# A change to a kernel

A Trainium2 kernel in Tile for eight cores. Each change is traced through the code before it is run; then its result is given, and at the end why.

## The inputs

From the reference program:

~~~python
kernel_name = 'mk_macaron_d1_jaxref_r2_1cf9a4'
~~~

The reference program's inputs, by name, type and shape, before any split over the cores:

~~~text
L0_attn_x: bfloat16 [4, 2048, 512]
L0_attn_ln_w: bfloat16 [512]
L0_attn_ln_b: bfloat16 [512]
L0_attn_W_in: bfloat16 [2048, 512]
L0_attn_W_conv: bfloat16 [1024, 4]
L0_attn_b_conv: bfloat16 [1024]
L0_attn_W_xproj: bfloat16 [64, 1024]
L0_attn_W_dt: bfloat16 [1024, 32]
L0_attn_b_dt: bfloat16 [1024]
L0_attn_A_log: bfloat16 [1024, 16]
L0_attn_D_skip: bfloat16 [1024]
L0_attn_W_out: bfloat16 [512, 1024]
L0_ffn_W_r: bfloat16 [512, 512]
L0_ffn_W_k: bfloat16 [512, 512]
L0_ffn_W_v: bfloat16 [512, 512]
L0_ffn_mu_r: bfloat16 [512]
L0_ffn_mu_k: bfloat16 [512]
~~~

## The kernel

This version passes the check below. Parts that the changes do not touch are left out, as marked.

~~~python
import numpy as np
import concourse.bass as bass
from concourse import mybir
from concourse.libnrt import (
    PhysicalAddress,
    get_dma_mask_from_physical,
    logical_to_physical_core_id,
)
BF = mybir.dt.bfloat16
F32 = mybir.dt.float32
ALU = mybir.AluOpType
ACT = mybir.ActivationFunctionType
POOL = mybir.EngineType.Pool
SP = mybir.EngineType.SP
P = 128
L = 2048
D = 512
TS = [512, 512, 512, 512]
NCH = len(TS)
OFF = [sum(TS[:c]) for c in range(NCH)]
TM = max(TS)
HM = TM // 2
N = 16
EPS = 1e-5
GRP = 4
NG = N // GRP
def input_shard_spec():
    b = ("core_a", "core_b")
    return {
        "L0_attn_x": (b, None, None),
        "L0_attn_W_conv": ("hbm", None),
        "L0_attn_b_conv": ("hbm",),
        "L0_attn_W_xproj": (None, "hbm"),
        "L0_attn_W_dt": ("hbm", None),
        "L0_attn_b_dt": ("hbm",),
        "L0_attn_A_log": ("hbm", None),
        "L0_attn_D_skip": ("hbm",),
    }
def _narrow(mask, n):
    out = 0
    for i in range(16):
        if mask >> i & 1 and n:
            out |= 1 << i
            n -= 1
    return out
def _phys(logical):
    return logical_to_physical_core_id(logical)
class Arm:
    def __init__(self, arm):
        self.arm = arm
        self.rank = arm.logical % 8
        self.base = arm.logical - self.rank
        self.h = self.rank % 2
        self.b = self.rank // 2
    def phys(self, rank):
        return PhysicalAddress.from_phys(_phys(self.base + rank), node_id=self.arm.node_id_4)
    def mask(self, src, dst, n):
        s, d = _phys(self.base + src), _phys(self.base + dst)
        if s == d:
            return _narrow(0xFFFF, n)
        return _narrow(get_dma_mask_from_physical(s, d), n)
    def dst(self, rank, n):
        pa = self.phys(rank)
        return dict(pid=pa.pnc, routing_id=pa.rid, dma_engine_mask=self.mask(self.rank, rank, n))
def kernel(tc, ins, outs):
    nc = tc.nc
    from contextlib import ExitStack
    with ExitStack() as st:
        K(tc, nc, ins, outs, st).run()
DG = (P + 1) * GRP
NE = 8
AHEAD_A = 5
AHEAD_X = 3
LAG = 6
class K:
    def __init__(self, tc, nc, ins, outs, st):
        self.tc, self.nc, self.ins, self.out, self.st = tc, nc, ins, outs[0], st
        self.x1r, self.fr, self.xts = {}, {}, {}
    def run(self):
        tc, nc, st = self.tc, self.nc, self.st
        self.W = st.enter_context(tc.tile_pool(name="w", bufs=1))
        self.S = st.enter_context(tc.tile_pool(name="s", bufs=2))
        self.PS = st.enter_context(tc.tile_pool(name="ps", bufs=2, space=bass.MemoryType.PSUM))
        self.DR = st.enter_context(tc.tile_pool(name="dr", bufs=2, space=bass.MemoryType.DRAM))
        W = self.W
        self.xn_all = [W.tile([P, 2, 4 * HM], BF, name=f"xn_all{c}") for c in range(2)]
        self.dbl_in = [W.tile([P, TM // P, 64], F32, name=f"dbl_in{c}") for c in range(3)]
        self.y_all = [W.tile([P, 2, 4 * HM], BF, name=f"y_all{c}") for c in range(2)]
        self.halo_in = [W.tile([P, 4], BF, name=f"halo_in{c}") for c in range(NCH + 1)]
        self.obuf = self.DR.tile([8, NCH, P, HM // P, D], BF, name="obuf", bufs=1)
        nc.gpsimd.memset(self.halo_in[0][:], 0.0)
        shared = [t[:] for t in self.xn_all + self.dbl_in + self.y_all + self.halo_in]
        shared.append(self.obuf[:])
        with tc.collective(replica_groups=[list(range(8))], shared_outs=shared, sems=5 * NCH + 2) as cc:
            self.cc = cc
            with tc.manual_schedule():
                self.body()
    def sem(self, kind, c):
        return self.cc.sems["xdyho".index(kind) * NCH + c]
    def late_sem(self, kind):
        return self.cc.sems[5 * NCH + "yo".index(kind)]
    def wk(self, shape, dtype, name="wk"):
        return self.PS.tile(shape, dtype, name=name, tag="wk", bufs=3)
    def setup(self):
        nc, W, S, ins = self.nc, self.W, self.S, self.ins
# ... lines 106 to 110 left out
        hx = S.tile([P, D], BF, name="hx", tag="th_b", bufs=2)
        nc.sync.dma_start(out=hx[0:1, :], in_=x[0][TS[0] // 2 - 1:TS[0] // 2, :])
        hy = S.tile([P, D], BF, name="hy", tag="u", bufs=2)
        def nat(src, shape, eng):
            t = S.tile(shape, BF, name="nat", tag="hh", bufs=4)
            eng.dma_start(out=t[:], in_=src)
            return t
        def sq(key):
            return ins[key][:].rearrange("(j p) c -> p j c", p=P)
        def raw(name, key, n, eng):
            t = W.tile([P, n], BF, name=name + "_b")
            eng.dma_start(out=t[:], in_=ins[key][:].rearrange("(k p) -> p k", p=P))
            return t
        muk_b = raw("muk", "L0_ffn_mu_k", 4, nc.scalar)
        mur_b = raw("mur", "L0_ffn_mu_r", 4, nc.scalar)
        natk = nat(sq("L0_ffn_W_k"), [P, 4, D], nc.scalar)
        natr = nat(sq("L0_ffn_W_r"), [P, 4, D], nc.sync)
        tab = np.zeros((8, P, 1), np.float32)
        for r in range(8):
            tab[r, :, 0] = r % 2
        tab = nc.inline_tensor(tab, name="half_masks")
        hm = W.tile([P, 1], F32, name="hm")
        nc.sync.dma_start(out=hm[:], in_=tab[bass.ds(pid, 1)].squeeze(0))
        natv = nat(sq("L0_ffn_W_v"), [P, 4, D], nc.sync)
        def src_in(z):
            return ins["L0_attn_W_in"][bass.ds(h * D + z * 2 * D, D), :].rearrange("(j p) c -> p j c", p=P)
        nat0 = nat(src_in(0), [P, 4, D], nc.sync)
        for c in range(1, NCH):
            nc.sync.dma_start(out=hy[c - 1:c, :], in_=x[0][bass.ds(h * (TS[c] // 2) + OFF[c] - 1, 1), :])
        ident32 = S.tile([P, P], F32, name="ident32", bufs=1, tag="x2")
# ... lines 141 to 143 left out
        self.ident = W.tile([P, P], BF, name="ident")
        nc.gpsimd.tensor_copy(self.ident[:], ident32[:])
        self.state = W.tile([P, 4, N], F32, name="state")
        nc.gpsimd.memset(self.state[:], 0.0)
        self.mhalf = W.tile([P, 2], F32, name="mhalf")
        nc.gpsimd.memset(self.mhalf[:], -0.5)
        self.junk = W.tile([P, 1], F32, name="junk")
        self.carry = W.tile([P, 4, 3], BF, name="carry")
        nc.gpsimd.memset(self.carry[:], 0.0)
        def f32(src, n, name):
            t = W.tile([P, n], F32, name=name)
            nc.vector.tensor_copy(t[:], src[:])
            return t
        def one_minus(src, name):
            t = W.tile([P, 4], F32, name=name)
            nc.vector.tensor_scalar(out=t[:], in0=src[:], scalar1=-1.0, scalar2=1.0, op0=ALU.mult, op1=ALU.add)
            return t
        muk = f32(muk_b, 4, "muk")
# ... lines 162 to 172 left out
        wcb = W.tile([P, 4, 4], BF, name="wcb")
        nc.gpsimd.dma_start(out=wcb[:], in_=ins["L0_attn_W_conv"][:].rearrange("(k p) j -> p k j", p=P))
        bconv_b = raw("bconv", "L0_attn_b_conv", 4, nc.gpsimd)
        natx = S.tile([P, D], BF, name="natx", tag="u", bufs=2)
        nc.gpsimd.dma_start(out=natx[0:64, :], in_=ins["L0_attn_W_xproj"][:])
        natd = W.tile([P, 4, 32], BF, name="natd")
        nc.gpsimd.dma_start(out=natd[:], in_=ins["L0_attn_W_dt"][:].rearrange("(k p) r -> p k r", p=P))
        alb = W.tile([P, 4, N], BF, name="alb")
# ... lines 181 to 196 left out
        def transpose_in(natt, emit):
            for k in range(4):
                ps = self.wk([P, 4 * P], BF)
                for j in range(4):
                    nc.tensor.transpose(out=ps[:, j * P:(j + 1) * P], in_=natt[:, j, k * P:(k + 1) * P],
                                        identity=self.ident[:])
                emit(k, ps)
        self.wrm, self.wrp, self.wkm, self.wkp, self.wv = (
            W.tile([P, 4, D], BF, name=n) for n in ("wrm", "wrp", "wkm", "wkp", "wv"))
        def two(dm, dp, m, m1):
            def emit(k, ps):
                evac(dm[:, k, :], ps[:], m[:, k:k + 1], "a")
                evac(dp[:, k, :], ps[:], m1[:, k:k + 1], "v")
            return emit
# ... lines 211 to 213 left out
        self.halo = W.tile([P, 4, NCH], BF, name="halo")
        def to_halo(xb, n, c):
            ps = self.wk([P, 4, 8], BF)
            for k in range(4):
                nc.tensor.transpose(out=ps[:, k, 0:n], in_=xb[:, k * P:(k + 1) * P], identity=self.ident[:n, :n])
            nc.vector.tensor_copy(self.halo[:, :, c:c + n], ps[:, :, 0:n])
# ... lines 220 to 222 left out
        self.xnT0 = S.tile([P, 4, HM + 1], BF, name="xnT", tag="xnT_f", bufs=1)
# ... lines 224 to 228 left out
        self.win = W.tile([P, 4, 2, D], BF, name="win")
        self.bin = W.tile([P, 2, 4], F32, name="bin")
        def rest():
# ... lines 232 to 244 left out
            self.A = W.tile([P, 4, N], F32, name="A")
# ... lines 246 to 250 left out
        def project(z, natt, lnw, wait=True):
            bps = self.PS.tile([P, 4], F32, name="bps", tag="yp", bufs=1)
            for k in range(4):
                ps = self.wk([P, 4 * P], BF)
                for j in range(4):
                    nc.tensor.transpose(out=ps[:, j * P:(j + 1) * P], in_=natt[:, j, k * P:(k + 1) * P],
                                        identity=self.ident[:])
                raw_t = S.tile([P, D], BF, name="raww", tag="th_b", bufs=2)
                nc.vector.tensor_copy(raw_t[:], ps[:])
                nc.scalar.activation(self.win[:, k, z, :], ps[:], ACT.Identity, scale=lnw[:, k:k + 1])
                def bias(k=k, raw_t=raw_t, bps=bps, z=z):
                    for j in range(4):
                        nc.tensor.matmul(bps[:, j:j + 1], raw_t[:, j * P:(j + 1) * P], lnb_b[:, k:k + 1],
                                         start=(k == 0 and j == 0), stop=(k == 3), skip_group_check=True)
                    if k == 3:
                        nc.vector.tensor_copy(self.bin[:, z, :], bps[:])
                if wait:
                    yield
                bias()
        def rest_of():
            wc = f32(wcb[:].rearrange("p k j -> p (k j)"), 16, "wc")
            self.bconv = f32(bconv_b, 4, "bconv")
            self.convd = W.tile([P, 4, 4, P], BF, name="convd")
            for k in range(4):
                for j in range(4):
                    nc.vector.tensor_scalar(out=self.convd[:, k, j, :], in0=self.ident[:],
                                            scalar1=wc[:, 4 * k + j:4 * k + j + 1],
                                            scalar2=1.0, op0=ALU.mult, op1=ALU.mult)
            self.wx = W.tile([P, 4, 64], BF, name="wx")
            ps = self.wk([P, 4, 64], BF)
            for k in range(4):
                nc.tensor.transpose(out=ps[:, k, :], in_=natx[0:64, k * P:(k + 1) * P], identity=self.ident[:64, :64])
            nc.vector.tensor_copy(self.wx[:], ps[:])
            self.wdt = W.tile([32, 4, P], BF, name="wdt")
            ps = self.wk([32, 4, P], BF)
            for k in range(4):
                nc.tensor.transpose(out=ps[:, k, :], in_=natd[:, k, :], identity=self.ident[:])
            nc.vector.tensor_copy(self.wdt[:], ps[:])
            self.warm(8)
            nc.vector.tensor_scalar(out=self.A[:], in0=self.A[:], scalar1=-1.0, scalar2=None, op0=ALU.mult)
            self.bdt = f32(bdt_b, 4, "bdt")
            dsk = f32(dsk_b, 4, "dsk")
            self.dskd = W.tile([P, 4, P], BF, name="dskd")
            for k in range(4):
                nc.vector.tensor_scalar(out=self.dskd[:, k, :], in0=self.ident[:], scalar1=dsk[:, k:k + 1],
                                        scalar2=1.0, op0=ALU.mult, op1=ALU.mult)
            yield
        self.sent = self.ffn_done = self.swapped = False
        return rest()
    def norm_rows(self, hy, to_halo):
        for xb in self.norm(hy[0:NCH - 1, :], "_b", NCH - 1, True):
            yield
        to_halo(xb, NCH - 1, 1)
    def preload(self, func):
        self.nc.scalar.activation(self.junk[:], self.mhalf[:, 0:1], func)
    def late(self):
        nc, W, S = self.nc, self.W, self.S
        self.wout = W.tile([P, 2, 4, D], BF, name="wout")
        ts = []
        for o in range(2):
            off = self.h * D if o == 0 else (1 - self.h) * D
            t = S.tile([P, 4, D], BF, name="nat", tag=("y", "x2")[o], bufs=1)
# ... lines 313 to 315 left out
        zero = S.tile([P, DG], BF, name="zero", tag="th_b", bufs=2)
        nc.gpsimd.memset(zero[:], 0.0)
        self.dz = [self.DR.tile([NG * TM // P, P * DG], BF, name=f"dz{i}", bufs=1) for i in range(2)]
# ... lines 319 to 323 left out
        for o in range(2):
            for k in range(4):
                ps = self.wk([P, D], BF)
                for j in range(4):
                    nc.tensor.transpose(out=ps[:, j * P:(j + 1) * P], in_=ts[o][:, j, k * P:(k + 1) * P],
                                        identity=self.ident[:])
                nc.scalar.copy(out=self.wout[:, o, k, :], in_=ps[:])
                yield
    def load_x(self, c):
        nc, H = self.nc, TS[c] // 2
        xt = self.S.tile([P, HM // P, D], BF, name="xt", tag="xt", bufs=1)
        src = self.ins["L0_attn_x"][0][bass.ds(self.h * H + OFF[c], H), :].rearrange("(i p) d -> p i d", p=P)
        nc.sync.dma_start(out=xt[:, 0:H // P, :], in_=src)
        self.xts[c] = xt
    def stats(self, a, who, p=P):
        nc = self.nc
        bs = self.S.tile([P, 6], F32, name="bs", tag="bs" + who, bufs=2)
        mv = self.S.tile([P, 2], F32, name="mv", tag="mv" + who, bufs=3)
        nc.vector.bn_stats(out=bs[:p, :], in_=a)
        nc.vector.bn_aggr(out=mv[:p, :], in_=bs[:p, :])
        return mv
    def norm(self, a, who, p=P, fast=False):
        nc = self.nc
        mv = self.stats(a, who, p)
        r = self.S.tile([P, 3], F32, name="rr", tag="rr" + who, bufs=2)
# ... lines 349 to 352 left out
        xb = self.S.tile([P, D], BF, name="xb", tag="xb" + who, bufs=2)
# ... lines 354 to 358 left out
            nc.vector.tensor_scalar(out=xb[:p, :], in0=a, scalar1=mv[:p, 0:1], scalar2=r[:p, 0:1],
                                    op0=ALU.subtract, op1=ALU.mult)
        else:
            nc.scalar.activation(xb[:p, :], a, ACT.Identity, scale=r[:p, 0:1], bias=r[:p, 2:3])
        yield xb[:p, :]
    def to_channels(self, src, i, dst):
        nc = self.nc
        ps = self.wk([P, 4, P], BF)
        for k in range(4):
            nc.tensor.transpose(out=ps[:, k, :], in_=src[:, k * P:(k + 1) * P], identity=self.ident[:])
        nc.scalar.copy(out=dst[:, :, i * P:(i + 1) * P], in_=ps[:])
    def ffn(self, xnT, H, fast, emit, who):
        nc, S = self.nc, self.S
        nb, mg = H // P, 512 // H
        ka = S.tile([P, 4, HM], BF, name="ka", tag="ka" + who, bufs=1)
        krs = []
        def square(m, kr):
            eng = nc.vector if fast else nc.gpsimd
            eng.tensor_tensor(out=ka[:, m:m + mg, :H], in0=kr, in1=kr, op=ALU.mult)
        for m2 in range(0, 4, mg):
            ps = self.wk([P, mg, H], F32)
            for mi in range(mg):
                m = m2 + mi
                for k in range(4):
                    nc.tensor.matmul(ps[:, mi, :], self.wkm[:, k, m * P:(m + 1) * P], xnT[:, k, 1:H + 1],
                                     start=(k == 0), stop=False)
                for k in range(4):
                    nc.tensor.matmul(ps[:, mi, :], self.wkp[:, k, m * P:(m + 1) * P], xnT[:, k, 0:H],
                                     start=False, stop=(k == 3))
                if mi % (mg // 2) == mg // 2 - 1 and mi < mg - 1:
                    yield "hold"
            kr = S.tile([P, mg * H], BF, name="kr", tag="kr" + who, bufs=1)
            kr = kr[:].rearrange("p (m t) -> p m t", m=mg)
            nc.scalar.activation(kr, ps[:], ACT.Relu)
            yield
            square(m2, kr)
        ths = []
        for i in range(nb):
            ps = self.wk([P, D], F32)
            for k in range(4):
                nc.tensor.matmul(ps[:], xnT[:, k, 1 + i * P:1 + (i + 1) * P], self.wrm[:, k, :],
                                 start=(k == 0), stop=False)
            yield "hold"
            for k in range(4):
                nc.tensor.matmul(ps[:], xnT[:, k, i * P:(i + 1) * P], self.wrp[:, k, :], start=False, stop=(k == 3))
            th = S.tile([P, D], BF, name="th", tag="th" + who, bufs=2)
            nc.scalar.activation(th[:], ps[:], ACT.Tanh, scale=0.5)
            ths.append(th)
            yield
        def block(i):
            ps = self.wk([P, D], F32)
            for k in range(4):
                nc.tensor.matmul(ps[:], ka[:, k, i * P:(i + 1) * P], self.wv[:, k, :], start=(k == 0), stop=(k == 3))
            yield "hold"
            if not fast:
                for _ in range(4):
                    yield "hold"
            g = S.tile([P, D], F32, name="g", tag="g" + who, bufs=2 if who == "_f" else 1)
            nc.vector.scalar_tensor_tensor(out=g[:], in0=ths[i][:], scalar=1.0, in1=ps[:], op0=ALU.add, op1=ALU.mult)
            yield
            yield from emit(i, g)
        self.ffn_done = True
        yield from self.stagger([block(i) for i in range(nb)], 1 if fast else 3)
    def stagger(self, gens, gap):
        live, step = [], 0
        while gens or live:
            if gens and step % gap == 0:
                live.append(gens.pop(0))
            said = []
            for g in list(live):
# ... lines 429 to 431 left out
                else:
                    said.append(w)
            if said or gens:
                yield "hold" if "hold" in said else None
            step += 1
    def front(self, c, fast=False):
        nc, S, tc, cc = self.nc, self.S, self.tc, self.cc
        T = TS[c]
        H, nb, nt = T // 2, T // 2 // P, T // P
        eng = nc.vector if fast else nc.gpsimd
        xt = self.xts[c]
        def start(i):
            norm = self.norm(xt[:, i, :], "_f")
            next(norm)
            yield
            next(norm)
            for _ in range(5):
                yield
            xb = next(norm)
            yield
            self.to_channels(xb, i, xnT[:, :, 1:])
            yield
        if c == 0:
            xnT = self.xnT0
        else:
            xnT = S.tile([P, 4, HM + 1], BF, name="xnT", tag="xnT_f", bufs=1)
            nc.scalar.copy(out=xnT[:, :, 0:1], in_=self.halo[:, :, c:c + 1])
            yield from self.stagger([start(i) for i in range(nb)], 1)
        x1r = S.tile([P, HM // P, D], BF, name="x1r", tag="x1r", bufs=3)
        self.x1r[c] = x1r
        xs_flat = S.tile([P, 4 * HM], BF, name="xs_own", tag="xs_own", bufs=1)[:, :4 * H]
        xs_own = xs_flat.rearrange("p (k t) -> p k t", k=4)
        def emit(i, g):
# ... lines 465 to 470 left out
            sc = S.tile([P, 8], F32, name="sc", tag="sc", bufs=2)
            xb = S.tile([P, D], BF, name="xb", tag="xb_f", bufs=2)
            ts, pool = eng.tensor_scalar, nc.gpsimd
            def power(o, i_):
                pool.tensor_tensor(out=sc[:, o:o + 1], in0=sc[:, i_:i_ + 1], in1=self.mhalf[:, 0:1], op=ALU.pow)
# ... lines 476 to 498 left out
            self.to_channels(xb, i, xs_own)
            nc.scalar.activation(x1r[:, i, :], g[:], ACT.Identity, scale=sc[:, 4:5], bias=sc[:, 5:6])
            yield
        yield from self.ffn(xnT, H, fast, emit, "_f")
        if c + 1 < NCH:
            self.load_x(c + 1)
        yield
        xf = self.xn_all[c % 2][:, :, :4 * H]
        xa = xf.rearrange("p f (k t) -> p f k t", k=4)
        for arm in tc.SwitchCoreId([POOL], n=128):
            a = Arm(arm)
# ... lines 510 to 512 left out
        if fast:
            self.preload(ACT.Silu)
            self.sent = True
        for _ in range(5):
            yield
        xs = S.tile([P, 4, TM + 3], BF, name="xs", tag="xs", bufs=1)
        xc, zs, de, uT = [], [], [], []
        nc.scalar.copy(out=xs[:, :, 0:3], in_=self.carry[:])
        for m in range(4):
            ps = self.wk([P, 2, H], F32)
            for k in range(4):
                nc.tensor.matmul(ps[:], self.win[:, k, 0, m * P:(m + 1) * P], xa[:, :, k, :],
                                 start=(k == 0), stop=(k == 3))
            nc.scalar.activation(xs[:, m, 3:3 + T].rearrange("p (f t) -> p f t", f=2), ps[:], ACT.Identity,
                                 bias=self.bin[:, 0, m:m + 1])
            yield
        nc.scalar.copy(out=self.carry[:], in_=xs[:, :, T:T + 3])
        def batch(mm, act):
            pss = []
            yield "want"
            for m in range(4):
# ... lines 534 to 536 left out
                ps = self.wk([P, T], F32)
                mm(m, ps)
                pss.append(ps)
                if m < 2:
                    yield "lock"
            for m in range(1, 4):
                act(m, pss[m])
            yield
        def conv(m, ps):
            for j in range(4):
                nc.tensor.matmul(ps[:], self.convd[:, m, j, :], xs[:, m, j:j + T], start=(j == 0), stop=(j == 3))
        def silu_x(m, ps):
            t = S.tile([P, TM], BF, name="xc", tag="xc", bufs=6)
            nc.scalar.activation(t[:, :T], ps[:], ACT.Silu, bias=self.bconv[:, m:m + 1])
            xc.append(t[:, :T])
        yield from batch(conv, silu_x)
        ps = self.wk([P, nt, 64], F32)
        for tb in range(nt):
            for k in range(4):
                nc.tensor.matmul(ps[:, tb, :], xc[k][:, tb * P:(tb + 1) * P], self.wx[:, k, :],
                                 start=(k == 0), stop=(k == 3))
        mine = S.tile([P, TM // P, 64], F32, name="mine", tag="u", bufs=2)[:, :nt]
        nc.scalar.copy(out=mine, in_=ps[:])
        yield
        yield
        di = self.dbl_in[c % 3][:, :nt]
        for arm in tc.SwitchCoreId([POOL], n=128):
            a = Arm(arm)
            cc.remote_dma(di, mine, remote_sem=self.sem("d", c), **a.dst(a.rank ^ 1, NE))
        cc.wait_inc(self.sem("d", c), NE, acquire=[di])
        def zin(m, ps):
            for k in range(4):
                nc.tensor.matmul(ps[:].rearrange("p (f t) -> p f t", f=2), self.win[:, k, 1, m * P:(m + 1) * P],
                                 xa[:, :, k, :], start=(k == 0), stop=(k == 3))
        def silu_z(m, ps):
            t = S.tile([P, TM], BF, name="zs", tag="zs", bufs=6)
            nc.scalar.activation(t[:, :T], ps[:], ACT.Silu, bias=self.bin[:, 1, m:m + 1])
            zs.append(t[:, :T])
        if fast:
            self.preload(ACT.Softplus)
        else:
            yield from batch(zin, silu_z)
        yield
        dbl = S.tile([P, TM // P, 64], BF, name="dbl", tag="dbl", bufs=2)
        nc.vector.tensor_tensor(out=dbl[:, :nt], in0=mine, in1=di, op=ALU.add)
        yield
        ps = self.wk([64, nt, P], BF)
        for tb in range(nt):
            nc.tensor.transpose(out=ps[:, tb, :], in_=dbl[:, tb, :], identity=self.ident[:])
        dT = S.tile([P, TM], BF, name="dT", tag="kr_f", bufs=1)[0:64]
        nc.scalar.copy(out=dT[:, :T], in_=ps[:].rearrange("r b t -> r (b t)"))
        cd = self.DR.tile([N, TM], BF, name="cd", bufs=2)
        nc.sync.dma_start(out=cd[:, :T], in_=dT[48:64, :T])
        bd, cr = [], []
        if c > 0:
            dz = self.dz[c % 2]
            for tb in range(nt):
                nc.sync.dma_start(out=dz[:].rearrange("(g b) (t s) -> t b g s", g=NG, s=DG)[:, tb, :, 0:GRP],
                                  in_=dbl[:, tb, 32:48].rearrange("p (g n) -> p g n", n=GRP))
        def bc(g):
            t = S.tile([P, TM * GRP], BF, name="bd", tag="bd", bufs=5)
            if c == 0:
                t = t[:].rearrange("p (b n t) -> p b n t", n=GRP, t=P)
                for tb in range(nt):
                    nc.gpsimd.affine_select(
                        out=t[:, tb],
                        in_=dbl[:, tb, 32 + g * GRP:32 + (g + 1) * GRP].unsqueeze(2).to_broadcast([P, GRP, P]),
                        pattern=[[0, GRP], [-1, P]], compare_op=ALU.is_equal, fill=0.0, base=0, channel_multiplier=1)
                t = t.rearrange("p b n t -> p b t n")
            else:
                nb4 = TM // P
                t = t[:].rearrange("p (b t n) -> p b t n", n=GRP, t=P)
                nc.sync.dma_start(out=t[:, :nt].rearrange("p b t n -> p b (t n)"),
                                  in_=dz[g * nb4:g * nb4 + nt, 0:P * P * GRP].rearrange("b (t f) -> t b f", t=P))
            bd.append(t)
            t = S.tile([P, GRP, TM], BF, name="cr", tag="cr", bufs=5)
            nc.sync.dma_start(out=t[:, :, :T], in_=cd[g * GRP:(g + 1) * GRP, :T].partition_broadcast(P))
            cr.append(t)
        self.fr[c] = (xc, zs, de, uT, bd, cr, bc)
        for g in range(NG if fast else 1):
            bc(g)
        yield
        def dtp(m, ps):
            nc.tensor.matmul(ps[:], self.wdt[:, m, :], dT[0:32, :T], start=True, stop=True)
        def softplus(m, ps):
            t = S.tile([P, TM], BF, name="de", tag="de", bufs=6)
            nc.scalar.activation(t[:, :T], ps[:], ACT.Softplus, bias=self.bdt[:, m:m + 1])
            de.append(t[:, :T])
        if fast:
            ps = self.wk([P, T], F32)
            dtp(0, ps)
            softplus(0, ps)
            self.preload(ACT.Exp)
        else:
            yield from batch(dtp, softplus)
        def turn(m):
            if not fast and m == 0:
                for _ in range(4):
                    yield
            u = S.tile([P, TM], BF, name="u", tag="u", bufs=2)[:, :T]
            nc.vector.tensor_tensor(out=u, in0=de[m], in1=xc[m], op=ALU.mult)
            yield
            if not fast:
                yield
            ps = self.wk([P, nt, P], BF)
            for tb in range(nt):
                nc.tensor.transpose(out=ps[:, tb, :], in_=u[:, tb * P:(tb + 1) * P], identity=self.ident[:])
            t = S.tile([P, TM // P, P], BF, name="uT", tag="uT", bufs=6)
            if fast and m == 0:
                nc.vector.tensor_copy(t[:, :nt], ps[:])
            else:
                nc.scalar.copy(out=t[:, :nt], in_=ps[:])
            uT.append(t)
            yield
        def later():
            yield "want"
            pss = []
            for m in range(1, 4):
                pss.append(self.wk([P, T], F32))
                dtp(m, pss[-1])
            for m in range(1, 4):
                softplus(m, pss[m - 1])
            yield
            yield from self.stagger([turn(m) for m in range(1, 4)], 1)
            yield from batch(zin, silu_z)
# ... lines 662 to 666 left out
    def scan(self):
        nc, S, tc, cc = self.nc, self.S, self.tc, self.cc
        its = [(c, m, n) for c in range(NCH) for m in range(4) for n in range(N)]
        dA, px, hh, accs, yps, ys = {}, {}, {}, [], {}, {}
        fronts, backs = [], [self.later(), self.late()]
        s0 = {}
        def entry(c, m):
            de = self.fr[c][2][m]
            d0 = S.tile([P, 1 + N], F32, name="d0", tag="d0", bufs=2)
            nc.scalar.copy(out=d0[:, 0:1], in_=de[:, 0:1])
            nc.scalar.activation(d0[:, 1:], self.A[:, m, :], ACT.Exp, scale=d0[:, 0:1])
            t = S.tile([P, N], BF, name="s0", tag="s0", bufs=2)
            nc.gpsimd.tensor_tensor(out=t[:], in0=d0[:, 1:], in1=self.state[:, m, :], op=ALU.mult)
            s0[c, m] = t
        def ex(g):
            c, m, n = its[g]
            t = S.tile([P, TM], F32, name="dA", tag="dA", bufs=AHEAD_A + 1)[:, :TS[c]]
            nc.scalar.activation(t, self.fr[c][2][m], ACT.Exp, scale=self.A[:, m, n:n + 1])
            dA[g] = t
        def dbx(g):
            c, m, n = its[g]
            uT, bd = self.fr[c][3:5]
            t = self.PS.tile([P, TM], F32, name="px", tag="px", bufs=4)[:, :TS[c]]
            nt = TS[c] // P
            for tb in ([] if fronts and backs else [0]) + list(range(nt)):
                nc.tensor.matmul(t[:, tb * P:(tb + 1) * P], uT[m][:, tb, :], bd[n // GRP][:, tb, :, n % GRP],
                                 start=True, stop=True)
                if tb == nt - 1 and c and m:
                    nc.tensor.matmul(t[:, 0:1], self.ident[:], s0[c, m][:, n:n + 1], start=False, stop=True,
                                     skip_group_check=True)
            px[g] = t
        def acc(g):
            c, m, n = its[g]
            xc, zs = self.fr[c][0:2]
            if n == 0:
                yps[c, m] = self.PS.tile([P, TM], F32, name="yp", tag="yp", bufs=1)[:, :TS[c]]
                nc.tensor.matmul(yps[c, m], self.dskd[:, m, :], xc[m], start=True, stop=False)
            nc.tensor.matmul(yps[c, m], self.ident[:], hh[g][:, n % GRP, :], start=False, stop=(n == N - 1))
        def gate(c, m):
            H = TS[c] // 2
            if m == 0:
                ys[c] = S.tile([P, 2, 4 * HM], BF, name="y", tag="y", bufs=1)[:, :, :4 * H]
            nc.vector.tensor_tensor(out=ys[c][:, :, m * H:(m + 1) * H], in0=yps[c, m].rearrange("p (f t) -> p f t", f=2),
                                    in1=self.fr[c][1][m].rearrange("p (f t) -> p f t", f=2), op=ALU.mult)
        def swap(c, k0=0, k1=4):
            H = TS[c] // 2
            ya, y = self.y_all[c % 2][:, :, k0 * H:k1 * H], ys[c][:, :, k0 * H:k1 * H]
            sem = self.late_sem("y") if k0 else self.sem("y", c)
            for arm in tc.SwitchCoreId([POOL], n=128):
                a = Arm(arm)
                cc.remote_dma(ya[:, 1], y[:, 1 - a.h], remote_sem=sem, **a.dst(a.rank ^ 1, NE))
                cc.remote_dma(ya[:, 0], y[:, a.h], remote_sem=sem, **a.dst(a.rank, NE))
            cc.wait_inc(sem, 2 * NE, acquire=[ya])
        said = {id(fronts): None, id(backs): None}
        def run(gens):
            other = backs if gens is fronts else fronts
            if said[id(other)] == "lock":
                return False
            if said[id(gens)] == "want" and said[id(other)] == "hold":
                return False
            while gens:
                said[id(gens)] = next(gens[0], "end")
                if said[id(gens)] != "end":
                    return True
                gens.pop(0)
            said[id(gens)] = None
            return False
        def flush(gens):
            other = backs if gens is fronts else fronts
            while gens:
                if not run(gens) and gens:
                    run(other)
        tasks = []
        def due(g, f):
            tasks.append((g, f))
        def do_tasks(g):
            while True:
                ready = [t for t in tasks if t[0] <= g]
                if not ready:
                    return
                t = min(ready, key=lambda t: t[0])
                tasks.remove(t)
                t[1]()
        total = len(its)
        for g in range(AHEAD_A):
            ex(g)
        for g in range(AHEAD_X):
            dbx(g)
        for g in range(total):
            c, m, n = its[g]
            i = g % (4 * N)
            if i == 0 and c + 1 < NCH:
                fronts.append(self.front(c + 1))
            if i == 4 * N - AHEAD_A - 1:
                flush(fronts)
            if c and n == 4 and m < 3:
                entry(c, m + 1)
            if g + AHEAD_A < total:
                ex(g + AHEAD_A)
            if g + AHEAD_X < total:
                dbx(g + AHEAD_X)
            if n % GRP == 0:
                hh[g] = S.tile([P, GRP * TM], BF, name="hh", tag="hh", bufs=4)[:, :GRP * TS[c]].rearrange(
                    "p (j t) -> p j t", j=GRP)
            else:
                hh[g] = hh[g - 1]
            nc.vector.tensor_tensor_scan(out=hh[g][:, n % GRP, :], data0=dA.pop(g), data1=px.pop(g),
                                         initial=self.state[:, m, n:n + 1] if c and m == 0 else 0.0, op0=ALU.mult, op1=ALU.add)
            if n % GRP == GRP - 1:
                q = n // GRP
                if c + 1 < NCH:
                    nc.gpsimd.tensor_copy(self.state[:, m, q * GRP:(q + 1) * GRP], hh[g][:, :, TS[c] - 1])
                eng = nc.vector if g == total - 1 else nc.gpsimd
                eng.tensor_tensor(out=hh[g], in0=hh[g], in1=self.fr[c][5][q][:, :, :TS[c]], op=ALU.mult)
                for j in range(GRP):
                    due(g + LAG + (j if q else 3 + j // 2), lambda k=g - GRP + 1 + j: acc(k))
                if m == 3 and q and c + 1 < NCH:
                    due(max(g + 1, g - i + 4 * N - AHEAD_A), lambda c=c, q=q: self.fr[c + 1][6](q))
                if n == N - 1:
                    due(g + LAG + GRP + 1, lambda c=c, m=m: gate(c, m))
                    if c == NCH - 1 and m == 2:
                        def send(c=c):
                            flush(backs)
                            swap(c, 0, 3)
                            backs.append(self.wait(2))
                            backs.append(self.back(c, True))
                        due(g + LAG + GRP + 3, send)
                    elif c == NCH - 1 and m == 3:
                        def send(c=c):
                            swap(c, 3, 4)
                            self.swapped = True
                        due(g + LAG + GRP + 3, send)
                    elif m == 3:
                        def send(c=c):
                            swap(c)
                            backs.append(self.wait(4))
                            backs.append(self.back(c))
                        due(g + LAG + GRP + 3, send)
            do_tasks(g)
            run(fronts)
            if i % 2 == 0 and i < 24 or i % 8 == 7:
                run(fronts)
            run(backs)
            if c == NCH - 1 and i % 3 == 2 and 16 < i < 54:
                run(backs)
        do_tasks(1 << 30)
        flush(backs)
    def wait(self, n):
        for _ in range(n):
            yield
    def back(self, c, fast=False):
        nc, S, tc, cc = self.nc, self.S, self.tc, self.cc
        T = TS[c]
        H, nb = T // 2, T // 2 // P
        eng = nc.vector if fast else nc.gpsimd
        ya = self.y_all[c % 2][:, :, :4 * H].rearrange("p o (k t) -> p o k t", k=4)
        x1r = self.x1r.pop(c)
        xnT = S.tile([P, 4, HM + 1], BF, name="xnT", tag="xnT_b", bufs=1)
        x2 = S.tile([P, HM // P, D], F32, name="x2", tag="x2", bufs=1)
        def halo():
            last = S.tile([P, 4], BF, name="last", tag="last", bufs=2)
            nc.scalar.copy(out=last[:], in_=xnT[:, :, H])
            if not fast:
                yield
            for arm in tc.SwitchCoreId([POOL], n=128):
                a = Arm(arm)
                to = c if a.h == 0 else c + 1
                if to < NCH:
                    cc.remote_dma(self.halo_in[to][:], last[:], remote_sem=self.sem("h", to), **a.dst(a.rank ^ 1, 4))
        def project(ps, i, ks, stop):
            for o in range(2):
                for k in ks:
                    nc.tensor.matmul(ps[:], ya[:, o, k, i * P:(i + 1) * P], self.wout[:, o, k, :],
                                     start=False, stop=stop and o == 1 and k == ks[-1])
                if o == 0 and len(ks) > 1:
                    yield "hold"
        def start(i):
            ps = self.wk([P, D], F32)
            nc.tensor.matmul(ps[:], self.ident[:], x1r[:, i, :], start=True, stop=False)
            if fast:
                yield from project(ps, i, range(3), False)
                while not self.swapped:
                    yield "hold"
                if i == nb - 1:
                    self.warm(10)
                yield from project(ps, i, [3], True)
                norm = self.norm(ps[:], "_b", fast=True)
                next(norm)
                nc.scalar.copy(out=x2[:, i, :], in_=ps[:])
                yield "hold"
                next(norm)
                yield "hold"
                xb = next(norm)
                yield
                self.to_channels(xb, i, xnT[:, :, 1:])
                if i == nb - 1:
                    yield from halo()
                yield
                return
            else:
                yield from project(ps, i, range(4), True)
                yield "hold"
                xb = S.tile([P, D], BF, name="xb", tag="xb_b", bufs=2)
                sm = S.tile([P, 6], F32, name="sm", tag="rr_b", bufs=2)
                ts = nc.gpsimd.tensor_scalar
                nc.scalar.activation(x2[:, i, :], ps[:], ACT.Identity, accum_out=sm[:, 0:1])
                ts(out=sm[:, 1:2], in0=sm[:, 0:1], scalar1=-1.0 / D, scalar2=1.0, op0=ALU.mult, op1=ALU.mult)
                for _ in range(4):
                    yield
                nc.scalar.activation(xb[:], x2[:, i, :], ACT.Square, bias=sm[:, 1:2], accum_out=sm[:, 2:3])
                ts(out=sm[:, 3:4], in0=sm[:, 2:3], scalar1=1.0 / D, scalar2=EPS, op0=ALU.mult, op1=ALU.add)
                nc.gpsimd.tensor_tensor(out=sm[:, 4:5], in0=sm[:, 3:4], in1=self.mhalf[:, 0:1], op=ALU.pow)
                nc.gpsimd.tensor_tensor(out=sm[:, 5:6], in0=sm[:, 4:5], in1=sm[:, 1:2], op=ALU.mult)
                for _ in range(5):
                    yield
                nc.scalar.activation(xb[:], x2[:, i, :], ACT.Identity, scale=sm[:, 4:5], bias=sm[:, 5:6])
                yield
            self.to_channels(xb, i, xnT[:, :, 1:])
            yield
        yield from self.stagger([start(i) for i in (range(nb)[::-1] if fast else range(nb))], 1 if fast else 2)
# ... lines 887 to 890 left out
        for arm in tc.SwitchCoreId([POOL], n=128):
            a = Arm(arm)
            if a.h == 1 or c > 0:
                cc.wait_inc(self.sem("h", c), 4, acquire=[hi[:]])
        if not fast:
            for _ in range(4):
                yield
        nc.scalar.copy(out=xnT[:, :, 0], in_=hi[:])
        ot = S.tile([P, HM // P, D], BF, name="ot", tag="ot", bufs=1)
        ob = self.obuf
        def send(i0, i1, sem):
            for arm in tc.SwitchCoreId([POOL], n=128):
                a = Arm(arm)
                cc.remote_dma(ob[a.rank, c][:, i0:i1], ot[:, i0:i1], remote_sem=sem, **a.dst(0, NE))
        def store(i0, i1, sem):
            for arm in tc.SwitchCoreId([POOL, SP], n=128):
                a = Arm(arm)
                if a.rank == 0:
                    cc.wait_inc(sem, 8 * NE, acquire=[ob[:, c, :, i0:i1]])
                    for h in range(2):
                        for i in range(i0, i1):
                            t0 = OFF[c] + h * H + i * P
                            nc.sync.dma_start(out=self.out[:, t0:t0 + P, :],
                                              in_=ob[:, c, :, i, :].rearrange("(b h) p d -> h b p d", h=2)[h])
        def emit(i, g):
            eng.tensor_tensor(out=ot[:, i, :], in0=g[:], in1=x2[:, i, :], op=ALU.add)
            if fast:
                send(i, i + 1, self.late_sem("o") if i else self.sem("o", c))
            yield
        yield from self.ffn(xnT, H, fast, emit, "_b")
        yield
        if fast:
# ... lines 923 to 930 left out
    def warm(self, n):
        ps = self.wk([P, D], F32)
        for _ in range(n):
            self.nc.tensor.matmul(ps[:], self.ident[:], self.win[:, 0, 0, :], start=True, stop=True)
    def body(self):
        rest = self.setup()
        for _ in self.front(0, True):
            next(rest, None)
        self.scan()
~~~

## The check

Each version is built for the chip and then run in the instruction-level simulator with its race detector on. The run must end, and the outputs must be finite and agree with the reference within bounds. A version can fail by a data race, a semaphore race, a deadlock, NaN or inf, wrong values, a read of memory that it has not written, or a refusal by the build. The simulator fills memory that was never written with NaN and refuses most reads of bytes that still belong to an earlier tile. Tile gives a tile its slot at its first write; tiles of one tag take their slots in the order in which the code first writes them, while other ready work may be reordered; a deadlock over slots is found when the kernel is built. The race detector takes semaphore waits and drains, with what follows from them, as order. Queue order serves between TensorE's matmuls and transposes, except in the row-tile case below; on another engine it does not order a compute instruction's write after an earlier compute instruction's read, whatever the distance. It also counts as data races, when nothing orders them, two engines on one PSUM bank and 32-partition quadrant, reads included; two matmuls from different row tiles of one tiling mode into one bank and quadrant; and two Pool instructions in which different Q7 cores both read or both write the same 16 partitions, the cores being counted from each operand's start partition. A wait on an engine's compute instruction covers its earlier compute instructions. Most reads of SBUF or PSUM bytes last written under another tensor's name are refused, padding included.

## Change 1, to the kernel above

~~~diff
--- before.py
+++ after.py
@@ -71,11 +71,13 @@
 NE = 8
 AHEAD_A = 5
 AHEAD_X = 3
+BUDGET = 1600
 LAG = 6
 class K:
     def __init__(self, tc, nc, ins, outs, st):
         self.tc, self.nc, self.ins, self.out, self.st = tc, nc, ins, outs[0], st
         self.x1r, self.fr, self.xts = {}, {}, {}
+        self.used = 0
     def run(self):
         tc, nc, st = self.tc, self.nc, self.st
         self.W = st.enter_context(tc.tile_pool(name="w", bufs=1))
@@ -335,6 +337,12 @@
         src = self.ins["L0_attn_x"][0][bass.ds(self.h * H + OFF[c], H), :].rearrange("(i p) d -> p i d", p=P)
         nc.sync.dma_start(out=xt[:, 0:H // P, :], in_=src)
         self.xts[c] = xt
+    def mm(self, out, lhsT, rhs, **kw):
+        self.used += rhs.free_size() if hasattr(rhs, "free_size") else int(np.prod(rhs.shape[1:]))
+        self.nc.tensor.matmul(out, lhsT, rhs, **kw)
+    def tp(self, **kw):
+        self.used += P
+        self.nc.tensor.transpose(**kw)
     def stats(self, a, who, p=P):
         nc = self.nc
         bs = self.S.tile([P, 6], F32, name="bs", tag="bs" + who, bufs=2)
@@ -365,7 +373,7 @@
         nc = self.nc
         ps = self.wk([P, 4, P], BF)
         for k in range(4):
-            nc.tensor.transpose(out=ps[:, k, :], in_=src[:, k * P:(k + 1) * P], identity=self.ident[:])
+            self.tp(out=ps[:, k, :], in_=src[:, k * P:(k + 1) * P], identity=self.ident[:])
         nc.scalar.copy(out=dst[:, :, i * P:(i + 1) * P], in_=ps[:])
     def ffn(self, xnT, H, fast, emit, who):
         nc, S = self.nc, self.S
@@ -380,10 +388,10 @@
             for mi in range(mg):
                 m = m2 + mi
                 for k in range(4):
-                    nc.tensor.matmul(ps[:, mi, :], self.wkm[:, k, m * P:(m + 1) * P], xnT[:, k, 1:H + 1],
+                    self.mm(ps[:, mi, :], self.wkm[:, k, m * P:(m + 1) * P], xnT[:, k, 1:H + 1],
                                      start=(k == 0), stop=False)
                 for k in range(4):
-                    nc.tensor.matmul(ps[:, mi, :], self.wkp[:, k, m * P:(m + 1) * P], xnT[:, k, 0:H],
+                    self.mm(ps[:, mi, :], self.wkp[:, k, m * P:(m + 1) * P], xnT[:, k, 0:H],
                                      start=False, stop=(k == 3))
                 if mi % (mg // 2) == mg // 2 - 1 and mi < mg - 1:
                     yield "hold"
@@ -396,11 +404,11 @@
         for i in range(nb):
             ps = self.wk([P, D], F32)
             for k in range(4):
-                nc.tensor.matmul(ps[:], xnT[:, k, 1 + i * P:1 + (i + 1) * P], self.wrm[:, k, :],
+                self.mm(ps[:], xnT[:, k, 1 + i * P:1 + (i + 1) * P], self.wrm[:, k, :],
                                  start=(k == 0), stop=False)
             yield "hold"
             for k in range(4):
-                nc.tensor.matmul(ps[:], xnT[:, k, i * P:(i + 1) * P], self.wrp[:, k, :], start=False, stop=(k == 3))
+                self.mm(ps[:], xnT[:, k, i * P:(i + 1) * P], self.wrp[:, k, :], start=False, stop=(k == 3))
             th = S.tile([P, D], BF, name="th", tag="th" + who, bufs=2)
             nc.scalar.activation(th[:], ps[:], ACT.Tanh, scale=0.5)
             ths.append(th)
@@ -408,7 +416,7 @@
         def block(i):
             ps = self.wk([P, D], F32)
             for k in range(4):
-                nc.tensor.matmul(ps[:], ka[:, k, i * P:(i + 1) * P], self.wv[:, k, :], start=(k == 0), stop=(k == 3))
+                self.mm(ps[:], ka[:, k, i * P:(i + 1) * P], self.wv[:, k, :], start=(k == 0), stop=(k == 3))
             yield "hold"
             if not fast:
                 for _ in range(4):
@@ -521,7 +529,7 @@
         for m in range(4):
             ps = self.wk([P, 2, H], F32)
             for k in range(4):
-                nc.tensor.matmul(ps[:], self.win[:, k, 0, m * P:(m + 1) * P], xa[:, :, k, :],
+                self.mm(ps[:], self.win[:, k, 0, m * P:(m + 1) * P], xa[:, :, k, :],
                                  start=(k == 0), stop=(k == 3))
             nc.scalar.activation(xs[:, m, 3:3 + T].rearrange("p (f t) -> p f t", f=2), ps[:], ACT.Identity,
                                  bias=self.bin[:, 0, m:m + 1])
@@ -544,7 +552,7 @@
             yield
         def conv(m, ps):
             for j in range(4):
-                nc.tensor.matmul(ps[:], self.convd[:, m, j, :], xs[:, m, j:j + T], start=(j == 0), stop=(j == 3))
+                self.mm(ps[:], self.convd[:, m, j, :], xs[:, m, j:j + T], start=(j == 0), stop=(j == 3))
         def silu_x(m, ps):
             t = S.tile([P, TM], BF, name="xc", tag="xc", bufs=6)
             nc.scalar.activation(t[:, :T], ps[:], ACT.Silu, bias=self.bconv[:, m:m + 1])
@@ -553,7 +561,7 @@
         ps = self.wk([P, nt, 64], F32)
         for tb in range(nt):
             for k in range(4):
-                nc.tensor.matmul(ps[:, tb, :], xc[k][:, tb * P:(tb + 1) * P], self.wx[:, k, :],
+                self.mm(ps[:, tb, :], xc[k][:, tb * P:(tb + 1) * P], self.wx[:, k, :],
                                  start=(k == 0), stop=(k == 3))
         mine = S.tile([P, TM // P, 64], F32, name="mine", tag="u", bufs=2)[:, :nt]
         nc.scalar.copy(out=mine, in_=ps[:])
@@ -566,7 +574,7 @@
         cc.wait_inc(self.sem("d", c), NE, acquire=[di])
         def zin(m, ps):
             for k in range(4):
-                nc.tensor.matmul(ps[:].rearrange("p (f t) -> p f t", f=2), self.win[:, k, 1, m * P:(m + 1) * P],
+                self.mm(ps[:].rearrange("p (f t) -> p f t", f=2), self.win[:, k, 1, m * P:(m + 1) * P],
                                  xa[:, :, k, :], start=(k == 0), stop=(k == 3))
         def silu_z(m, ps):
             t = S.tile([P, TM], BF, name="zs", tag="zs", bufs=6)
@@ -582,7 +590,7 @@
         yield
         ps = self.wk([64, nt, P], BF)
         for tb in range(nt):
-            nc.tensor.transpose(out=ps[:, tb, :], in_=dbl[:, tb, :], identity=self.ident[:])
+            self.tp(out=ps[:, tb, :], in_=dbl[:, tb, :], identity=self.ident[:])
         dT = S.tile([P, TM], BF, name="dT", tag="kr_f", bufs=1)[0:64]
         nc.scalar.copy(out=dT[:, :T], in_=ps[:].rearrange("r b t -> r (b t)"))
         cd = self.DR.tile([N, TM], BF, name="cd", bufs=2)
@@ -617,7 +625,7 @@
             bc(g)
         yield
         def dtp(m, ps):
-            nc.tensor.matmul(ps[:], self.wdt[:, m, :], dT[0:32, :T], start=True, stop=True)
+            self.mm(ps[:], self.wdt[:, m, :], dT[0:32, :T], start=True, stop=True)
         def softplus(m, ps):
             t = S.tile([P, TM], BF, name="de", tag="de", bufs=6)
             nc.scalar.activation(t[:, :T], ps[:], ACT.Softplus, bias=self.bdt[:, m:m + 1])
@@ -640,7 +648,7 @@
                 yield
             ps = self.wk([P, nt, P], BF)
             for tb in range(nt):
-                nc.tensor.transpose(out=ps[:, tb, :], in_=u[:, tb * P:(tb + 1) * P], identity=self.ident[:])
+                self.tp(out=ps[:, tb, :], in_=u[:, tb * P:(tb + 1) * P], identity=self.ident[:])
             t = S.tile([P, TM // P, P], BF, name="uT", tag="uT", bufs=6)
             if fast and m == 0:
                 nc.vector.tensor_copy(t[:, :nt], ps[:])
@@ -747,7 +755,7 @@
                 t = min(ready, key=lambda t: t[0])
                 tasks.remove(t)
                 t[1]()
-        total = len(its)
+        total, credit = len(its), 0
         for g in range(AHEAD_A):
             ex(g)
         for g in range(AHEAD_X):
@@ -758,6 +766,7 @@
             if i == 0 and c + 1 < NCH:
                 fronts.append(self.front(c + 1))
             if i == 4 * N - AHEAD_A - 1:
+                print("DBG", c, len(fronts), len(backs))
                 flush(fronts)
             if c and n == 4 and m < 3:
                 entry(c, m + 1)
@@ -803,12 +812,18 @@
                             backs.append(self.back(c))
                         due(g + LAG + GRP + 3, send)
             do_tasks(g)
-            run(fronts)
-            if i % 2 == 0 and i < 24 or i % 8 == 7:
-                run(fronts)
-            run(backs)
+            credit = min(credit + BUDGET, BUDGET)
+            def step(gens):
+                self.used = 0
+                run(gens)
+                return self.used
+            credit -= step(fronts)
+            if credit > 0 or c == NCH - 1:
+                credit -= step(backs)
+            if i < 40 and credit > 0:
+                credit -= step(fronts)
             if c == NCH - 1 and i % 3 == 2 and 16 < i < 54:
-                run(backs)
+                step(backs)
         do_tasks(1 << 30)
         flush(backs)
     def wait(self, n):
@@ -836,13 +851,13 @@
         def project(ps, i, ks, stop):
             for o in range(2):
                 for k in ks:
-                    nc.tensor.matmul(ps[:], ya[:, o, k, i * P:(i + 1) * P], self.wout[:, o, k, :],
+                    self.mm(ps[:], ya[:, o, k, i * P:(i + 1) * P], self.wout[:, o, k, :],
                                      start=False, stop=stop and o == 1 and k == ks[-1])
                 if o == 0 and len(ks) > 1:
                     yield "hold"
         def start(i):
             ps = self.wk([P, D], F32)
-            nc.tensor.matmul(ps[:], self.ident[:], x1r[:, i, :], start=True, stop=False)
+            self.mm(ps[:], self.ident[:], x1r[:, i, :], start=True, stop=False)
             if fast:
                 yield from project(ps, i, range(3), False)
                 while not self.swapped:
~~~

### Trace

1. The diff, hunk by hunk.
 - Constants and `__init__`: `BUDGET = 1600`, `self.used = 0`. Python values only.
 - `mm` and `tp`: wrappers that add the moving width (P for a transpose) to `self.used`, then issue the same instruction.
 - `to_channels`, `ffn`, `front`, `back`: calls go through the wrappers; operands, banks and flags unchanged.
 - `scan`: `credit` is added, a print precedes `flush(fronts)`, and the fixed stepping of `fronts` and `backs` becomes conditional on credit. This alters the order in which code touches tags wk, y, x2, x1r, px, yp.

2. Wrappers. Is an operand or keyword lost? `self.nc.tensor.matmul(out, lhsT, rhs, **kw)` passes start and stop on; `transpose(**kw)` gets out, in_ and identity. `rhs.free_size()` is guarded only by `hasattr`; if it counts elements, `xnT[:, k, 1:H + 1]` gives 256 and `self.wrm[:, k, :]` gives 512. No instruction changes legality. `late`, `scan`'s own matmuls and `warm` remain uncounted.

3. `step` sets `self.used = 0`, runs one generator and returns the use. `credit -= step(fronts)` reads the old credit first, which is harmless because `step` does not touch it. Credit is capped at 1600 with no floor, so debt accumulates. The old `run(backs)` was unconditional; now it needs `credit > 0` or the last chunk.

4. Front costs in chunk 0 (`front(1)`, H=256, mg=2). Taking the left-out `stagger` lines to drop finished generators, the starts give nine yields, F1 to F9, with 512 columns at F8 and F9. F10 to F17 are the `ffn` halves: 8×256 or 4×512, so 2048 each. F18 and F21 are the `block` matmuls, 2048 each, and F18 to F25 say "hold".

5. Running `backs = [later, late]` against that.
 - g0: F1, B1 ("want"), F2. g1: F3, B2 (three `dtp`, 1536), F4. g2: F5, B3, F6. g3: F7, B4 (`uT[1]`), F8.
 - g4: F9, B5, credit 576, F10 takes it to -1472.
 - g5 to g12: one front step each, 2048 against a refill of 1600: -1920, -2368, down to -5056 at F18. No back step.
 - g13 to g16: F19 to F22, with 2048 more at F21; credit -704 after g16.
 - g17: 896, B6. g18: B7, the "want" of the `zin` batch, F26.
 - g19: B8, "lock", 2048. g20: B9. g21: B10, 2048, credit -1344.
 - g22: 256, B11, 2048, credit -1792. g23: negative. g24: 1408, B12, the first step of `late`.

6. Do the lists filled by `later` exist in time? `dbx` at g=13 needs `uT[1]`, appended at g3; `ex` at g=11 needs `de[1]`, appended at g1. `gate(0, 0)` is due at 15+6+4+1 = 26 and reads `zs[0]`, which B11 supplies by g22. These close, with `zs` leaving a margin of about four iterations.

7. Does `front(1)` reach `self.dz[c % 2]` before `late` creates it? After `emit` come 1+5+4+5+2+5+1+1 yields, so the use lies over twenty front steps after F26. B12 at g24 precedes that unless `late` yields before the creation. The zero fills are left out. No fault established here.

8. `late` holds another resource: `tag=("y", "x2")[o], bufs=1`. Its first weight tile occupies the only "y" slot, shared with `ys[c] = S.tile(..., name="y", tag="y", bufs=1)`, first written by `gate(0, 0)` at g=26. Where did the earlier stepping place the transposes? With one back step per g, `later`'s `zin` batch ended about g9 and `late` began about g10, leaving some sixteen steps before the gate for the four o=0 transposes. Now `late` begins at g24, and `do_tasks` at g26 runs before that iteration's step. Only B12 and B13 precede the gate. At best k=0 and k=1 are emitted; k=2 and k=3 come after it.

9. Is that fatal? The gate on VectorE waits for the "y" slot, which waits for TensorE's o=0 transposes. TensorE must reach k=3 without needing anything behind the gate. The next `yp` tile (bufs=1) is opened by `acc(16)`, due at 19+6+3 = 28; it needs the gate to release `yps[0, 0]`. Also `dbx(31)` at g=28 needs a fourth-back px slot from scan 27, behind the gate on VectorE. So all four transposes must be emitted by the end of g27: B12 to B15 at g24 to g27, with none missed and no earlier yield inside `late`.

10. Can `late` keep that pace? Part of it (lines 313-315 and 319-323) is left out, as is most of `emit`, which sets when the 2048-column `win` steps start and remove credit. If any yield stands before the transpose loop, or one of those back steps is refused, k=3 falls after `acc(16)`. Then, in issue order, TensorE at `acc(16)` waits for VectorE's gate, the gate waits for the slot, and the slot waits for a transpose queued behind `acc(16)`. That is a cycle over slots. The body is written inside `tc.manual_schedule()`, so a queued transpose cannot overtake the blocked accumulation.

11. If `late` started after the gate instead, its "y" load would wait for `swap(0)` at g=76, with its transposes ahead of the accumulations that feed that swap: the same kind of cycle.

12. Remaining places. wk: "want", "hold" and "lock" are still checked in `run`, and a locked `backs` regains credit because blocked `fronts` use none. Still, debt stretches holds across more iterations with `bufs=3`, a further risk. x1r: `bufs=3` needs `back(0)` to read before `front(3)` writes; a chunk refills 64×1600 = 102400 columns, against roughly 50000 for front and 30000 for back, so this closes by volume. Flags and banks of each accumulation are unchanged, so no new PSUM conflict appears.

13. Weighing. No access loses a wait, and values stay the same if the build orders everything. The exposed place is the single "y" slot: the o=0 transposes move from well before `gate(0, 0)` to straddling it at best, with at best one iteration before `acc(16)`. The left-out lines of `late` decide whether that margin survives. The forecast is a deadlock over slots found at build; a pass remains possible if `late` has no earlier yield.

Verdict before the run: it deadlocks (chance of passing: 32 in 100).

### Result

The version deadlocked.

~~~text
concourse.bass_interp.DeadlockException: Deadlock detected!
Tile y_1647 (needed by I-1648, InstTensorTensor from kernel.py::717) is waiting for a slot of tag 'y' (without tag= or offset=, a tile's tag is its name) of pool 's' (bufs=1); all of that tag's slots are held by nat_1606.
Tile px_1669 (needed by I-1670, InstMatmult from kernel.py::700) is waiting for a slot of tag 'px' (without tag= or offset=, a tile's tag is its name) of pool 'ps' (bufs=4); all of that tag's slots are held by px_1586, px_1618, px_1641, px_1652.
Tile dA_1667 (needed by I-1668, InstActivation from kernel.py::692) is waiting for a slot of tag 'dA' (without tag= or offset=, a tile's tag is its name) of pool 's' (bufs=6); all of that tag's slots are held by dA_1547, dA_1569, dA_1584, dA_1616, dA_1639, dA_1650.
If the tiles on a line above must be live at the same time, raise bufs= for their tag or give some of them another tag.
Core 0, ins I-1657, InstTensorScalarPtr from kernel.py::782 deadlocked waiting for instruction I-1648, InstTensorTensor from kernel.py::717 to start in instruction I-1657
Core 0, ins I-1658, InstTensorCopy from kernel.py::787 deadlocked waiting for instruction I-1657, InstTensorScalarPtr from kernel.py::782 to complete in instruction I-1658
Core 0, ins I-1659, InstTensorTensor from kernel.py::789 deadlocked waiting for instruction I-1658, InstTensorCopy from kernel.py::787 to complete in instruction I-1659
Core 0, ins I-1659, InstTensorTensor from kernel.py::789 deadlocked waiting for instruction I-1657, InstTensorScalarPtr from kernel.py::782 to complete in instruction I-1659
Core 0, ins I-1671, InstMatmult from kernel.py::700 deadlocked waiting for instruction I-1670, InstMatmult from kernel.py::700 to start in instruction I-1671
Core 0, ins I-1672, InstMatmult from kernel.py::700 deadlocked waiting for instruction I-1670, InstMatmult from kernel.py::700 to start in instruction I-1672
Core 0, ins I-1673, InstMatmult from kernel.py::700 deadlocked waiting for
~~~

## Trying a fix

Steps 8 to 10 found this: nat_1606 is the o=0 weight in `late`, y_1647 belongs to `gate(0, 0)` at g=26, and px_1669 is `dbx(31)`. Repair can supply back steps throughout chunk 0, whatever the credit, so `late` finishes its transposes before that gate.

~~~diff
--- before.py
+++ after.py
@@ -819,5 +819,5 @@
                 return self.used
             credit -= step(fronts)
-            if credit > 0 or c == NCH - 1:
+            if credit > 0 or c in (0, NCH - 1):
                 credit -= step(backs)
             if i < 40 and credit > 0:
~~~

In chunk 0 `backs` gets a step each iteration again, so `late` should begin near g=11 and emit its four o=0 transposes before g=26. Their use is still charged, so `fronts` gets fewer second steps and `flush(fronts)` may have more left at i=58. Chunks 1 and 2 keep the credit rule; a starved `back(0)` could still block x1r or wk, or race with a later swap. By volume it keeps up, so a pass is more likely than not. Chance of passing: 72 in 100.

The patched version passed the check.

The run confirms that back attempts in chunk 0 whatever the credit cure the fault; nothing ran on a chip. The cause's "throughout chunk 0" and "before that gate" ask for more than is needed: by step 9, o=0 transposes by the end of g=27 suffice. The forecast's "a step each iteration" is an attempt, since `run` may refuse. The patch gives up the credit guard on `backs` in chunk 0. Its volume estimate for chunks 1 and 2 stays unproven.

## Why change 1 failed

The rule comes from the code and the terms of the check: tiles of one tag share slots in order of first write, and the last reader of the old tile must not queue behind work that waits for the new one. Before the change `run(backs)` was called in every iteration, which by step 8 brought `late` to about g=10 and protected the single "y" slot by emission order alone. With the change, debt from the front steps held `late` back to g=24, and its last o=0 transpose was not emitted by g=27. It then stood on TensorE behind `dbx(31)`, which waits for scan 27, which stands behind the gate that waits for the slot.

On a chip. The build stops while the instructions are being ordered, so no program exists and nothing reaches a chip.

The trace in hindsight. Steps 8 to 10 decided it, and the ids confirm the start of `late` at g=24. Step 10 is false in one place: "in issue order, TensorE at `acc(16)` waits". Both fall in g=28, but `dbx(31)` is emitted before `do_tasks`, and the message names that matmul, I-1670; step 9 had it. The doubt about the pace closes: only id 1649 lies between the gate and dA_1650, too few for a wk tile, four transposes and a copy, so no transposing step came after the gate within g=26, and step 9 left no room for a miss. Reordering did not rescue the build. Steps 4, 5, 7 and 10 leaned on left-out lines of `stagger`, `batch`, `emit` and `late`. The `zs` margin of step 6 held: the gate I-1648, which takes `zs[0]`, was emitted. The wk doubt of step 12 stays open in the failing version; the patched version built and ran.

To carry over. When a change makes generator steps conditional on a budget, list each tag whose slots can all be held by one of them when other code needs one; a tag with one slot is the plainest case. Check that the old tile's last reader is emitted before the first instruction on its engine that waits, directly or through others, for the new tile's writer.
